# A change to a kernel

A Trainium2 kernel in raw Bass. Each change is traced through the code before it is run; then its result is given, and at the end why.

## The inputs

The reference program's inputs, by name, type and shape:

~~~text
L0_attn_x: float32 [2, 1024, 128]
L0_attn_Wq: float32 [128, 128]
L0_attn_Wk: float32 [128, 128]
L0_attn_Wv: float32 [128, 128]
L0_attn_Wbeta: float32 [128, 32]
L0_attn_bbeta: float32 [32]
L0_attn_Wo: float32 [128, 128]
L0_attn_bo: float32 [128]
L0_attn_ln_gamma: float32 [128]
L0_attn_ln_beta: float32 [128]
L0_ffn_router_w: float32 [8, 128]
L0_ffn_w1: float32 [8, 128, 512]
L0_ffn_w2: float32 [8, 512, 128]
L0_c: float32 [2, 128]
L0_wmod: float32 [128, 768]
~~~

## The kernel

This version passes the check below. Parts that the changes do not touch are left out, as marked.

~~~python
import numpy as np
import concourse.bass as bass
from concourse import mybir
from contextlib import ExitStack
F32 = mybir.dt.float32
BF16 = mybir.dt.bfloat16
U32 = mybir.dt.uint32
ALU = mybir.AluOpType
ACT = mybir.ActivationFunctionType
AX = mybir.AxisListType
P = 128
B, S, DM = 2, 1024, 128
H, DH, C = 16, 8, 2
HC = H * C
ROPE_HALF = DH // 2
NE, FF = 8, 512
TOPK = 2
NTOK = B * S
PAIRS = NTOK * TOPK
# ... lines 20 to 23 left out
TG = 4
GPB = S // (TG * P)
GROUPS = B * GPB
BLK = 32
BPT = P // BLK
# ... lines 29 to 38 left out
GT = TG * P
RW = DM + 2
CM = CAP - 1
CT = CM // P
ARENA = 24064
ROWS = 12 * 512
FA = (CT + 1) // 2
CH = 1 + FA * P
NHALF = [(0, CH), (CH, CAP - CH)]
# ... lines 48 to 57 stand in the diff
    _at += _w
NCONST = _at
WALL = 3 * DM + HC
ROWV = 3 * DM + HC
def constants():
    c = np.zeros((P, NCONST), np.float32)
    p = np.arange(P)
    r, t = p[:, None], p[None, :]
    same = r // BLK == t // BLK
    c[:, COL["ident"]] = np.eye(P)
# ... lines 68 to 79 left out
    c[:, COL["smask"]] = (p // (C * DH))[:, None] == (np.arange(SW) // E1)[None, :]
    c[:, COL["tri"]] = r < t
    c[:, COL["spread"]] = r % (HALF * C) == t // DH
    col = np.arange(TG * 2 * BPT)[None, :] // BPT
    c[:, COL["tile_half"]] = (p // (HALF * C))[:, None] == col
    c[:, COL["blk"]] = (p // BLK)[:, None] == np.arange(BPT)[None, :]
    inv = (1.0 / 10000.0 ** (np.arange(0, DH, 2, dtype=np.float32) / np.float32(DH))).astype(np.float32)
    ang = (np.arange(S, dtype=np.float32)[:, None] * inv[None, :]).astype(np.float32)
    tab = lambda f: np.tile(f(ang).astype(np.float32).reshape(S // P, P, ROPE_HALF).transpose(1, 0, 2).reshape(P, -1), (1, B))
    c[:, COL["cos"]] = tab(np.cos)
# ... lines 90 to 96 stand in the diff
VECTOR_OUT = [g for g in OUT_ORDER if g not in POOL_OUT]
class Event:
    def __init__(self, sem, per, ahead):
        self.sem, self.per, self.ahead = sem, per, per if ahead else 0
    def now(self, step, k=None):
        return step * self.per + (self.ahead + (self.per if k is None else k))
    def before(self, step, k=None):
        assert self.ahead
        return step * self.per + (self.per if k is None else k)
class Part:
    def __init__(self, g, step, lo, hi, banks):
        self.g, self.step, self.lo, self.hi = g, step, lo, hi
        self.n = hi - lo
        self.tiles = range(lo, hi)
        self.T_y, self.T_o, self.T_n, self.T_l, self.T_h = banks
        self.stats = 2 * (2 * lo + 1) if lo else 0
def program(nc, x_d, wall_d, wo_d, rows_d, rwt_d, w1_d, w2_d, ct_d, wmod_d, const_d, bo_d, out_d):
# ... lines 114 to 121 stand in the diff
        return w2_d[bass.ds(e, 1), :, :].rearrange("e (f p) h -> p (e f) h", p=P)
    ctx = ExitStack()
    with ctx:
        def sb(name, shape, dt=F32):
            return ctx.enter_context(nc.sbuf_tensor(name, shape, dt))
        def sem(name):
            return ctx.enter_context(nc.semaphore(name))
        ahead_of = {"dve": [], "act": [], "pe": [], "pool": [], "sp": []}
        def event(name, per, ahead=None):
            e = Event(sem(name), per, ahead)
            if ahead:
                ahead_of[ahead].append(e)
            return e
        const = sb("const", [P, NCONST])
        K = {n: const[:, s] for n, s in COL.items()}
# ... lines 137 to 158 left out
        gate_b = sb("gate_b", [P, B, GPB, DM])
# ... lines 160 to 164 left out
        def carver():
            at = [0]
            def carve(*shape):
                n = int(np.prod(shape))
                v = arena[:, at[0]:at[0] + n]
                at[0] += n
                assert at[0] <= ARENA
                names = "abcd"[:len(shape)]
                return v.rearrange(f"p ({' '.join(names)}) -> p {' '.join(names)}", **dict(zip(names, shape)))
            return carve
        carve = carver()
        X = sb("X", [P, GROUPS, TG * DM])
# ... lines 177 to 226 left out
        row = sb("row", [P, TG, TOPK, RW])
        lg = sb("lg", [P, TG, NE])
        mx = sb("mx", [P, TG, NE])
        ix = sb("ix", [P, TG, NE], U32)
        ef = sb("ef", [P, TG, TOPK])
        oh = sb("oh", [P, TG, TOPK, NE])
        msk = sb("msk", [P, TG, NE], BF16)
        pre = sb("pre", [P, TG + 1, NE], BF16)
        rm = sb("rm", [P, TG, TOPK, NE])
        rk = sb("rk", [P, TG, TOPK])
        ov = sb("ov", [P, TG, TOPK])
# ... lines 238 to 243 stand in the diff
        w0 = sb("w0", [P, TG])
        carve = carver()
        w1t = sb("w1t", [P, 2, FF])
        w2t = sb("w2t", [P, 2, FT, DM])
        xb = carve(2, CT, RW)
        lastx = sb("lastx", [NE, RW])
        last_p = sb("last_p", [P, 2, DM])
# ... lines 251 to 257 stand in the diff
        orow = carve(2, CT, DM)
# ... lines 259 to 264 stand in the diff
        T4 = ps[:, 4, :]
        T5 = ps[:, 5, :]
        T6 = ps[:, 6, :]
# ... lines 268 to 277 left out
        s_filled = sem("dram_filled")
# ... lines 279 to 284 left out
        s_trib = sem("tri_done")
# ... lines 286 to 352 left out
        lg_done = event("logits_done", 1)
        mx_done = event("top_done", TG)
        ix_done = event("top_index", TG)
# ... lines 356 to 368 stand in the diff
        w2_in = [event(f"w2_in{u}", 16) for u in range(2)]
        xb_in = [event(f"xb_in{u}", 16) for u in range(2)]
        s_lastx, s_lastT, s_lastT_sb = sem("last_in"), sem("last_T"), sem("last_T_sb")
        bT_ps = [event(f"slots_T_ps{u}", 1) for u in range(2)]
        bT_done = [event(f"slots_T{u}", 3, "dve") for u in range(2)]
        meta_done = [event(f"slot_meta{u}", 1) for u in range(2)]
        up_ps = [event(f"up_ps{u}", 2 * FT, "pe") for u in range(2)]
        hid_done = [event(f"hidden{u}", 2 * FT, "act") for u in range(2)]
        r_ps = [event(f"rows_ps{u}", CT, "pe") for u in range(2)]
        last_done = [event(f"last_products{u}", FT, "dve") for u in range(2)]
        r_done = [event(f"rows_done{u}", CT + 1, "dve") for u in range(2)]
        osc = [event(f"rows_out{u}", 16 * CT) for u in range(2)]
# ... lines 381 to 388 stand in the diff
        def whole(g):
            return Part(g, g, 0, TG, (T6, T7, T4, T4, T5))
        half_a = Part(GROUPS - 1, GROUPS - 1, 0, TG // 2, (T4, T5, T4, T4, T5))
        half_b = Part(GROUPS - 1, GROUPS, TG // 2, TG, (T6, T7, T6, T6, T7))
        def rope_table(name, g):
            v = K[name].rearrange("p (g t d) -> p g t d", g=GROUPS, t=TG)[:, bass.ds(g, 1), :, :]
# ... lines 395 to 402 stand in the diff
        def apart(eng):
            eng.sem_inc(s_apart, 1)
        def start_ahead(eng, who):
# ... lines 406 to 408 left out
        def _(sp):
            sp.dma_start(X[:, 0].rearrange("p (t c) -> p t c", c=DM), x_v[0]).then_inc(s_x0, 16)
# ... lines 411 to 418 left out
            sp.dma_start(X[:, 1:].rearrange("p g (t c) -> p (g t) c", c=DM),
# ... lines 420 to 422 left out
                sp.dma_start(w1t[:, u, :], w1_v(u)).then_inc(w1_in[u].sem, 16)
                sp.dma_start(w2t[:, u], w2_v(u)).then_inc(w2_in[u].sem, 16)
            sp.wait_ge(s_fillms, 3)
# ... lines 426 to 432 stand in the diff
                sp.sem_inc(rows_left.sem, 1)
            sp.wait_ge(scat.sem, scat.now(GROUPS - 1))
            def slots(e):
                return disp_d[bass.ds(e * CAP, CM), :].rearrange("(p a) c -> p (a c)", a=CT)
            sp.dma_start(xb[:, 0, :, :].rearrange("p a c -> p (a c)"), slots(0)).then_inc(xb_in[0].sem, 16)
            sp.dma_start(lastx[:], disp_d[0:NE * CAP, :].rearrange("(e s) c -> e s c", s=CAP)[:, CM, :]).then_inc(s_lastx, 16)
            sp.dma_start(xb[:, 1, :, :].rearrange("p a c -> p (a c)"), slots(1)).then_inc(xb_in[1].sem, 16)
            def next_slots(u, i):
                sp.wait_ge(bT_ps[u].sem, bT_ps[u].now(i))
                sp.wait_ge(meta_done[u].sem, meta_done[u].now(i))
                sp.dma_start(xb[:, u, :, :].rearrange("p a c -> p (a c)"), slots(i * 2 + (u + 2))).then_inc(xb_in[u].sem, 16)
            def outs_gone(u, i):
                sp.wait_ge(osc[u].sem, osc[u].now(i))
                sp.sem_inc(outs_left[u].sem, 1)
            for i in range(NE // 2 - 1):
# ... lines 448 to 451 left out
                sp.wait_ge(r_ps[0].sem, r_ps[0].now(i))
                sp.dma_start(w2t[:, 0], w2_v(i * 2 + 2)).then_inc(w2_in[0].sem, 16)
                outs_gone(0, i)
                sp.wait_ge(up_ps[1].sem, up_ps[1].now(i))
                sp.dma_start(w1t[:, 1, :], w1_v(i * 2 + 3)).then_inc(w1_in[1].sem, 16)
# ... lines 457 to 467 stand in the diff
                else:
                    sp.wait_ge(s_yo, VECTOR_OUT.index(g) + 1)
                sp.dma_start(out_v[g], yo[:, g]).then_inc(s_out, 16)
            sp.wait_ge(s_out, 16 * GROUPS)
        @block.gpsimd
        def _(pool):
            g_ = nc.gpsimd
            g_.memset(half_neg[:], -0.5).then_inc(s_ms, 1)
            g_.memset(one_neg[:], -1.0).then_inc(s_ms, 1)
            g_.memset(ones_row[:], 1.0).then_inc(s_ms, 1)
            g_.memset(ones_col[:], 1.0).then_inc(s_ms, 1)
            g_.memset(ones_b[:], 1.0).then_inc(s_ms, 1)
            start_ahead(pool, "pool")
            pool.wait_ge(s_ms, 5)
            def inv_std(p, n):
                pool.wait_ge(stats_b.sem, stats_b.now(p.g, p.stats + (n + 1) * (2 * p.n + 1)))
                g_.tensor_tensor(rstd[:, 0, p.lo:p.hi], ve[:, 0, p.lo:p.hi], half_neg[:, 0, p.lo:p.hi], ALU.pow).then_inc(rstd_done.sem, 1)
            def gated_rows(p):
# ... lines 486 to 492 stand in the diff
                pool.wait_ge(prow_done.sem, prow_done.now(p.step))
                apart(pool)
                for t in p.tiles:
                    for k in range(TOPK):
                        pool.indirect_dma_start(disp_d, bass.IndirectOffsetOnAxis(ap=idx[:, t, k:k + 1], axis=0),
                                                row[:, t, k, :], None, bounds_check=ROWS - 1, oob_is_err=False).then_inc(scat.sem, 16)
            def group_table(v, g, tiles=TG):
                return v[:].rearrange("p b g c -> p (b g) c")[:, bass.ds(g, 1), :].to_broadcast([P, tiles, DM])
            def rows_of(v, g):
                return v[:, bass.ds(g, 1), :].rearrange("p g (t c) -> p (g t) c", c=DM)
            def rope_products(g):
                pool.wait_ge(raw_done.sem, raw_done.now(g))
                uv = raw[:, :, 0:2 * DM].rearrange("p t (h r d) -> p t h r d", r=2, d=ROPE_HALF)
                g_.tensor_tensor(m3[:], uv[:, :, :, 0, :], rope_table("sin", g), ALU.mult).then_inc(rope_b.sem, 1)
                g_.tensor_tensor(m4[:], uv[:, :, :, 1, :], rope_table("cos", g), ALU.mult).then_inc(rope_b.sem, 1)
            def residual_bias(g):
# ... lines 509 to 511 left out
                g_.tensor_tensor(x_, x_, group_table(attn_b, g), ALU.add).then_inc(xb_done.sem, 1)
            def query_factors(g):
                pool.wait_ge(ex_done.sem, ex_done.now(g))
                g_.tensor_tensor(fq[:], ex[:, 0:TG * HC].unsqueeze(2).to_broadcast([P, TG * HC, NSUB]),
                                 K["qmask"].unsqueeze(1).to_broadcast([P, TG * HC, NSUB]), ALU.mult).then_inc(fq_done.sem, 1)
            def keys_decayed(g):
                pool.wait_ge(phi_done.sem, phi_done.now(g))
                for t in range(TG):
                    f = ex[:, (2 * TG + t) * HC:(2 * TG + t + 1) * HC].rearrange("p (h c) -> p h c", c=C)
                    g_.tensor_tensor(ks[:, t], phi[:, t, H:2 * H, :].unsqueeze(2).to_broadcast([P, H, C, DH]),
                                     f.unsqueeze(3).to_broadcast([P, H, C, DH]), ALU.mult).then_inc(ks_done.sem, 1)
            def mask_states(g, t):
# ... lines 524 to 526 left out
                else:
                    pool.wait_ge(att_ps.sem, att_ps.before(g, TG - 1 + t))
                pairs = [P, BPT * 2, SW // PW, PW]
                g_.tensor_tensor(sbd[:, t % 2].rearrange("p j a (h w) -> p (j a) h w", w=PW),
                                 state[:, BPT * t:BPT * (t + 1)].rearrange("p j a w -> p (j a) w").unsqueeze(2).to_broadcast(pairs),
                                 K["smask"].rearrange("p (h w) -> p h w", w=PW).unsqueeze(1).to_broadcast(pairs), ALU.mult).then_inc(sbd_done.sem, 1)
# ... lines 533 to 559 left out
            for n, at in enumerate((slice(1, 2), slice(2, GROUPS + 1))):
                pool.wait_ge(stats_a.sem, stats_a.now(0 if n == 0 else GROUPS - 1))
                g_.tensor_tensor(rstd[:, at], ve[:, at], half_neg[:, at], ALU.pow).then_inc(s_rstd, 1)
# ... lines 563 to 568 left out
            residual_bias(0)
            for g in range(GROUPS - 1):
                pool_body(g, True)
# ... lines 572 to 597 stand in the diff
            act.preload_act_table_set("natural_log_exp_and_others")
            start_ahead(act, "act")
            act.wait_ge(s_cs, 1)
            a_.activation(c_e[:], c_s[:], ACT.Exp, scale=-1.0).then_inc(s_ce, 1)
            def rows_of(v, g):
                return v[:, bass.ds(g, 1), :].rearrange("p g (t c) -> p (g t) c", c=DM)
            def normalised(g):
                act.wait_ge(s_shift, 2 if g else 1)
                at = bass.ds(g + 1, 1)
                for t in range(TG):
                    a_.activation(n1[:, t, :], rows_of(X, g)[:, t, :], ACT.Identity, bias=shift[:, at, t],
                                  scale=rstd[:, at, t]).then_inc(n1_done.sem, 1)
            def layer_input(g):
                act.wait_ge(n1T.sem, n1T.now(g))
                act.wait_ge(s_modc_sb, 3)
                a_.activation(hT[:], T4, ACT.Identity, bias=modc[:, 0, bass.ds(g, 1)], scale=modc[:, 1, bass.ds(g, 1)]).then_inc(hT_done.sem, 1)
# ... lines 614 to 622 left out
            def factors(g):
# ... lines 624 to 628 left out
                a_.activation(ex[:], T4[:, 0:3 * TG * HC], ACT.Exp, scale=-1.0).then_inc(ex_done.sem, 1)
                if g:
                    act.wait_ge(st_done.sem, st_done.now(g - 1))
                a_.activation(dec[:], T4[:, 3 * TG * HC:3 * TG * HC + TG * 2 * BPT], ACT.Exp, scale=-1.0).then_inc(dec_done.sem, 1)
# ... lines 633 to 641 left out
            def keys_T(g):
                act.wait_ge(tk.sem, tk.now(g))
                a_.copy(kT[:], T4).then_inc(kT_done.sem, 1)
            def values(g):
# ... lines 646 to 649 left out
                for j in range(BPT):
                    a_.mul(vx[:, :, j, :], v1[:].rearrange("p t h e -> p t (h e)"), K["blk"][:, j:j + 1]).then_inc(vx_done.sem, 1)
# ... lines 652 to 665 left out
            def second_input(p):
                act.wait_ge(n2T.sem, n2T.now(p.step))
                at = bass.ds(p.g, 1)
# ... lines 669 to 745 left out
        def _(dve):
# ... lines 747 to 782 left out
                v_.tensor_tensor(m1[:], uv[:, :, :, 0, :], rope_table("cos", g), ALU.mult).then_inc(rope_a.sem, 1)
                v_.tensor_tensor(m2[:], uv[:, :, :, 1, :], rope_table("sin", g), ALU.mult).then_inc(rope_a.sem, 1)
# ... lines 785 to 816 left out
            def states(g, t, first=False):
                dve.wait_ge(u_ps.sem, u_ps.now(g, t + 1))
                for j in range(BPT):
                    n = BPT * t + j
                    for a in range(2):
# ... lines 822 to 831 left out
                        at = (2 * t + a) * BPT + j
# ... lines 833 to 850 left out
            def own_norm(p):
# ... lines 852 to 854 left out
                for t in p.tiles:
                    v_.scalar_tensor_tensor(z3[:, t, :], p.T_o[:, t * P:(t + 1) * P], mv[:, 0, t, 0:1], ag, ALU.subtract, ALU.mult).then_inc(z3_done.sem, 1)
                dve.wait_ge(rstd_done.sem, rstd_done.now(p.step, 1))
                dve.wait_ge(xb_done.sem, xb_done.now(p.g))
                for t in p.tiles:
                    dve.wait_ge(z3_done.sem, z3_done.now(p.g, t + 1))
                    v_.scalar_tensor_tensor(x2[:, t, :], z3[:, t, :], rstd[:, 0, t:t + 1], rows_of(X, p.g)[:, t, :], ALU.mult, ALU.add).then_inc(x2_done.sem, 1)
            def second_statistics(p):
                layernorm(x2, 0, stats_b.sem, stats_b.now(p.g, p.stats + 2 * p.n + 1), p.lo, p.hi,
                          ready=lambda t: (x2_done.sem, x2_done.now(p.g, t + 1)))
            def second_norm(p):
                dve.wait_ge(rstd_done.sem, rstd_done.now(p.step, 2))
                for t in p.tiles:
                    v_.tensor_scalar(n2[:, t, :], x2[:, t, :], mv[:, 0, t, 0:1], rstd[:, 0, t:t + 1], ALU.subtract, ALU.mult).then_inc(n2_done.sem, 1)
            def choice(p):
                at = slice(p.lo, p.hi)
                dve.wait_ge(lg_ps.sem, lg_ps.now(p.step))
                v_.tensor_copy(lg[:, at], p.T_l[:, 0:TG * NE].rearrange("p (t e) -> p t e", e=NE)[:, at]).then_inc(lg_done.sem, 1)
                dve.wait_ge(lg_done.sem, lg_done.now(p.step))
# ... lines 874 to 880 left out
                v_.tensor_tensor(dl[:, at], mx[:, at, 1], mx[:, at, 0], ALU.subtract).then_inc(dl_done.sem, 1)
                dve.wait_ge(ix_done.sem, ix_done.now(p.g, p.hi))
                v_.tensor_copy(ef[:, at], ix[:, at, 0:TOPK]).then_inc(choice_steps.sem, 1)
                if p.lo == 0:
                    v_.tensor_copy(pre[:, 0, :], pre[:, TG, :]).then_inc(pre_done.sem, 1)
                dve.wait_ge(choice_steps.sem, choice_steps.now(p.step, 1))
                v_.tensor_tensor(oh[:, at], K["iota"].unsqueeze(1).unsqueeze(1).to_broadcast([P, p.n, TOPK, NE]),
                                 ef[:, at].unsqueeze(3).to_broadcast([P, p.n, TOPK, NE]), ALU.is_equal).then_inc(choice_steps.sem, 1)
                dve.wait_ge(choice_steps.sem, choice_steps.now(p.step, 2))
                v_.tensor_tensor(msk[:, at], oh[:, at, 0, :], oh[:, at, 1, :], ALU.add).then_inc(choice_steps.sem, 1)
                dve.wait_ge(choice_steps.sem, choice_steps.now(p.step, 3))
                for t in p.tiles:
                    dve.wait_ge(pre_done.sem, pre_done.now(p.g, t + 1))
                    v_.tensor_tensor(pre[:, t + 1, :], pre[:, t, :], msk[:, t, :], ALU.add).then_inc(pre_done.sem, 1)
            def slot(p):
                at = slice(p.lo, p.hi)
                dve.wait_ge(rk_ps.sem, rk_ps.now(p.step))
# ... lines 898 to 900 left out
                f.then_inc(slot_steps.sem, 1)
                dve.wait_ge(slot_steps.sem, slot_steps.now(p.step, 1))
                v_.tensor_reduce(rk[:, at], rm[:, at], AX.X, ALU.add).then_inc(slot_steps.sem, 1)
                dve.wait_ge(slot_steps.sem, slot_steps.now(p.step, 2))
                v_.tensor_scalar(ov[:, at], rk[:, at], float(CAP), 1e6, ALU.is_ge, ALU.mult).then_inc(slot_steps.sem, 1)
                v_.scalar_tensor_tensor(sl[:, at], ef[:, at], float(CAP), rk[:, at], ALU.mult, ALU.add).then_inc(slot_steps.sem, 1)
                dve.wait_ge(slot_steps.sem, slot_steps.now(p.step, 4))
                dve.wait_ge(rows_left.sem, rows_left.before(p.g))
                v_.tensor_tensor(idx[:, at], sl[:, at], ov[:, at], ALU.add).then_inc(idx_done.sem, 1)
            def weights(p):
                at = slice(p.lo, p.hi)
                dve.wait_ge(de_done.sem, de_done.now(p.step))
                v_.tensor_scalar(dp[:, at], de[:, at], 1.0, None, ALU.add).then_inc(slot_steps.sem, 1)
                dve.wait_ge(slot_steps.sem, slot_steps.now(p.step, 5))
                v_.reciprocal(w0[:, at], dp[:, at]).then_inc(slot_steps.sem, 1)
# ... lines 916 to 922 stand in the diff
                v_.tensor_tensor(x_, x2[:, p.lo:p.hi, :], gh[:, p.lo:p.hi, :], ALU.add).then_inc(base_done.sem, 1)
            def dve_body(g, more):
                n = g + 1
# ... lines 926 to 937 left out
                if more:
                    dve.wait_ge(st_done.sem, st_done.now(g))
                    v_.tensor_scalar(state[:, 0], state[:, 0], K["keep"][:, bass.ds(n, 1)], None, ALU.mult).then_inc(carry_done.sem, 1)
# ... lines 941 to 951 left out
                    states(n, 1)
                    second_norm(whole(g))
                    choice(whole(g))
# ... lines 955 to 961 stand in the diff
                    own_norm(half_a)
                    normed(g, 2)
                    second_statistics(half_a)
# ... lines 965 to 982 left out
            v_.tensor_scalar(c_s[:], c_e[:], 1.0, None, ALU.add).then_inc(s_cs, 1)
# ... lines 984 to 986 left out
            v_.tensor_tensor(c_silu[:], cT[:], c_e[:], ALU.mult).then_inc(s_csilu, 1)
            dve.wait_ge(s_csilu, 1)
            v_.tensor_copy(c_rep[:], c_silu[:].unsqueeze(2).to_broadcast([P, B, P])).then_inc(s_crep, 1)
# ... lines 990 to 999 left out
            v_.tensor_scalar(modc[:, 1:4:2, :], modc[:, 1:4:2, :], 1.0, None, ALU.add).then_inc(s_modc_sb, 1)
            for g in range(1, GROUPS):
                statistics(g)
            clipped_logits(0)
            shifts(2, 2, GROUPS + 1)
            dve.wait_ge(s_const, 16)
            v_.tensor_copy(tri_b[:], K["tri"]).then_inc(s_trib, 1)
# ... lines 1007 to 1013 stand in the diff
            dve.wait_ge(s_modb, 1)
            for b in range(B):
# ... lines 1016 to 1026 left out
            v_.tensor_scalar(gsign[:], gv, 0.0, 2.0, ALU.is_ge, ALU.mult).then_inc(s_gate, 1)
            v_.tensor_scalar(gates[:], gv, -1.0, 0.25, ALU.mult, ALU.max).then_inc(s_gate, 1)
# ... lines 1029 to 1031 left out
            for n in range(2):
                v_.scalar_tensor_tensor(gates[:, :, n, :], gsign[:, :, n, :], -1.0, gabs[:, :, n, :], ALU.add, ALU.mult).then_inc(s_gate, 1)
# ... lines 1034 to 1037 left out
            for out_, j in ((attn_g, 1), (attn_b, 2)):
                v_.tensor_tensor(out_[:], per_group(gates[:, :, 0, :]),
                                 vecs[:, j * DM:(j + 1) * DM].unsqueeze(1).unsqueeze(1).to_broadcast([P, B, GPB, DM]), ALU.mult).then_inc(s_tables, 1)
            v_.tensor_copy(gate_b[:], per_group(gates[:, :, 1, :])).then_inc(s_tables, 1)
# ... lines 1042 to 1044 left out
            def last_slots():
                v_.memset(lastT[:, NE:NE + 1], 0.0).then_inc(s_lastT_sb, 1)
                dve.wait_ge(s_lastT, 1)
                v_.tensor_copy(lastT[:, 0:NE], T6[:, 0:NE]).then_inc(s_lastT_sb, 1)
                dve.wait_ge(s_lastT_sb, 2)
            def slots_T(u, i, e):
                dve.wait_ge(bT_ps[u].sem, bT_ps[u].now(i))
                dve.wait_ge(up_ps[u].sem, up_ps[u].before(i))
                v_.tensor_copy(bT[:, u, 1:513], T4).then_inc(bT_done[u].sem, 1)
                v_.tensor_copy(bT[:, u, 513:CAP], T5[:, 0:P]).then_inc(bT_done[u].sem, 1)
                if isinstance(e, int) and e == 0:
                    last_slots()
                v_.tensor_copy(bT[:, u, 0:1], lastT[:, e:e + 1] if isinstance(e, int) else lastT[:, bass.ds(e, 1)]).then_inc(bT_done[u].sem, 1)
            def slot_meta(u, i):
# ... lines 1059 to 1064 stand in the diff
                for a in range(lo, hi):
                    dve.wait_ge(r_ps[u].sem, r_ps[u].now(i, a + 1))
                    v_.tensor_scalar(orow[:, u, a, :], row_bank(u, a)[:, 0:P], meta[:, u, a, 1:2], None, ALU.mult).then_inc(r_done[u].sem, 1)
            def last_products(u, i):
                dve.wait_ge(w2_in[u].sem, w2_in[u].now(i))
                dve.wait_ge(hid_done[u].sem, hid_done[u].now(i, FT))
                v_.tensor_scalar(last_p[:, u], w2t[:, u, 0, :], hid[:, u, 0, 0:1], None, ALU.mult).then_inc(last_done[u].sem, 1)
                for f in range(1, FT):
                    dve.wait_ge(last_done[u].sem, last_done[u].now(i, f))
                    v_.scalar_tensor_tensor(last_p[:, u], w2t[:, u, f, :], hid[:, u, f, 0:1], last_p[:, u], ALU.mult, ALU.add).then_inc(last_done[u].sem, 1)
# ... lines 1075 to 1110 stand in the diff
            start_ahead(pe, "pe")
            pe.wait_ge(s_vec, 16)
            pe.wait_ge(s_ms, 5)
# ... lines 1114 to 1116 left out
            for n, j in enumerate((0, 1, 3, 4)):
                f = mm(ps[:, 0, n * B:(n + 1) * B], wmod[:, j * DM:(j + 1) * DM], c_silu[:], start=True, stop=True)
# ... lines 1119 to 1121 left out
            def tr(out, in_, **kw):
                return nc.tensor.transpose(out, in_, ident[0:in_.shape[0], 0:in_.shape[0]])
# ... lines 1124 to 1142 left out
            def exponents(g):
# ... lines 1144 to 1146 left out
                mm(T4[:, 448:448 + BPT], rv, K["blk"], start=True, stop=True).then_inc(sum_ps.sem, 1)
# ... lines 1148 to 1214 left out
            def scores(g, t):
                pe.wait_ge(w_done.sem, w_done.now(g, t) if t else w_done.before(g))
                apart(pe)
                def head_groups(w, j, st, mv_, **kw):
                    at = w * P
# ... lines 1220 to 1236 left out
            def output_T(p):
                pe.wait_ge(y_done.sem, y_done.now(p.g, p.hi))
# ... lines 1239 to 1248 left out
            def out_project(p):
                pe.wait_ge(yT_done.sem, yT_done.now(p.step))
# ... lines 1251 to 1259 left out
            def route(p):
                pe.wait_ge(h2T_done.sem, h2T_done.now(p.step))
# ... lines 1262 to 1264 left out
                for t in p.tiles:
                    f = tr(p.T_h[:, t * P:(t + 1) * P], h2T[:, t * P:(t + 1) * P])
                f.then_inc(h2_ps.sem, 1)
            def ranks(p):
                pe.wait_ge(lg_done.sem, lg_done.now(p.step))
                pe.wait_ge(pre_done.sem, pre_done.now(p.g, p.hi + 1))
                rk_o = p.T_l[:, 64 + p.lo * NE:64 + p.hi * NE]
                mm(rk_o, tri_b[:], msk[:, p.lo:p.hi].rearrange("p t e -> p (t e)"), start=True, stop=False)
                mm(rk_o, ones_b[:], pre[:, p.lo:p.hi, :].rearrange("p t e -> p (t e)"), start=False, stop=True).then_inc(rk_ps.sem, 1)
            def pe_body(g, more):
# ... lines 1275 to 1281 stand in the diff
                    project(n)
                attention(g, 1)
                tile_ahead(g, 3)
# ... lines 1285 to 1304 left out
                else:
                    pe.wait_ge(slot_steps.sem, slot_steps.before(g))
                    pe.wait_ge(row_done.sem, row_done.before(g))
# ... lines 1308 to 1325 left out
            pe.wait_ge(s_crep, 1)
            for b in range(B):
                mm(ps[:, 2 + 4 * b, :], c_rep[:, b, :], wmod[:, 0:512], start=True, stop=True)
# ... lines 1329 to 1335 stand in the diff
            decayed_query_T(0)
            pe.wait_ge(s_gate, 2)
            adds(0, 0, first=True)
# ... lines 1339 to 1341 left out
            for g in range(GROUPS - 1):
                pe_body(g, True)
            pe_body(GROUPS - 1, False)
            def slots_T(u, i):
# ... lines 1346 to 1348 left out
                else:
                    pe.wait_ge(bT_done[1].sem, bT_done[1].before(i))
# ... lines 1351 to 1353 left out
            def up(u, i, lo, hi):
                if lo == 0:
                    pe.wait_ge(w1_in[u].sem, w1_in[u].now(i))
                    pe.wait_ge(bT_done[u].sem, bT_done[u].now(i))
                for k in range(lo, hi):
                    f, n = UPS[k]
                    c0, cn = NHALF[n]
                    if k >= 4:
                        pe.wait_ge(hid_done[u].sem, hid_done[u].now(i, k - 3))
                    elif u:
                        pe.wait_ge(hid_done[0].sem, hid_done[0].now(i, 5 + k))
                    else:
                        pe.wait_ge(hid_done[1].sem, hid_done[1].before(i, 5 + k))
                    mm(ps[:, k % 4, 0:cn], w1t[:, u, f * P:(f + 1) * P], bT[:, u, c0:c0 + cn], start=True, stop=True).then_inc(up_ps[u].sem, 1)
            def down(u, i, lo, hi):
                if lo == 0:
# ... lines 1370 to 1376 stand in the diff
                            pe.wait_ge(r_done[0].sem, r_done[0].now(i, made_))
                        else:
                            pe.wait_ge(r_done[1].sem, r_done[1].before(i, made_))
# ... lines 1380 to 1386 stand in the diff
            def expert(u, i, after):
                up(u, i, 0, UPS_A)
                down(u, i, 0, FA)
# ... lines 1390 to 1411 stand in the diff
    from concourse.bass_utils import run_bass_kernel_spmd as _run
    a = {k: np.asarray(v) for k, v in inputs.items()}
    arrays = {
        "x": a["L0_attn_x"],
        "wall": np.concatenate([a["L0_attn_Wq"], a["L0_attn_Wk"], a["L0_attn_Wv"], a["L0_attn_Wbeta"]], axis=1),
        "wo": a["L0_attn_Wo"],
        "rows": np.concatenate([a["L0_attn_bo"], a["L0_attn_ln_gamma"], a["L0_attn_ln_beta"], a["L0_attn_bbeta"]])[None, :],
# ... lines 1419 to 1433 left out
~~~

## The check

Each version is built for the chip and then run in the instruction-level simulator with its race detector on. The run must end, and the outputs must be finite and agree with the reference within bounds. A version can fail by a data race, a semaphore race, a deadlock, NaN or inf, wrong values, a read of memory that it has not written, or a refusal by the build. The simulator fills memory that was never written with NaN and refuses most reads of bytes that still belong to an earlier tile. The race detector takes semaphore waits and drains, with what follows from them, as order. Queue order serves between TensorE's matmuls and transposes, except in the row-tile case below; on another engine it does not order a compute instruction's write after an earlier compute instruction's read, whatever the distance. It also counts as data races, when nothing orders them, two engines on one PSUM bank and 32-partition quadrant, reads included; two matmuls from different row tiles of one tiling mode into one bank and quadrant; and two Pool instructions in which different Q7 cores both read or both write the same 16 partitions, the cores being counted from each operand's start partition. A wait on an engine's compute instruction covers its earlier compute instructions. Most reads of SBUF or PSUM bytes last written under another tensor's name are refused, padding included.

## Change 1, to the kernel above

~~~diff
--- before.py
+++ after.py
@@ -48,10 +48,12 @@
 FT = FF // P
 UPS = [(f, n) for n in range(2) for f in range(FT)]
 UPS_A = FT + 1
-LAST_AT = CT - 2
+def last_at(e):
+    return CT - 2 if e < NE - 1 else FA - 1
 _widths = [("ident", P), ("gk", NSUB * P), ("own", P), ("cq", P), ("ck", P), ("kbias", NSUB),
            ("qmask", NSUB), ("later", P), ("hmask", HG), ("smask", SW), ("tri", P), ("spread", P), ("tile_half", TG * 2 * BPT), ("blk", BPT),
-           ("cos", GROUPS * TG * ROPE_HALF), ("sin", GROUPS * TG * ROPE_HALF), ("keep", GROUPS), ("iota", NE), ("pid", TG * TOPK)]
+           ("cos", GROUPS * TG * ROPE_HALF), ("sin", GROUPS * TG * ROPE_HALF), ("keep", GROUPS), ("iota", NE), ("pid", TG * TOPK), ("to_token", TG * TOPK),
+           ("skip_last", 2)]
 COL, _at = {}, 0
 for _n, _w in _widths:
     COL[_n] = slice(_at, _at + _w)
@@ -90,7 +92,9 @@
     c[:, COL["sin"]] = tab(np.sin)
     c[:, COL["keep"]] = (np.arange(GROUPS) % GPB != 0)[None, :]
     c[:, COL["iota"]] = np.arange(NE)[None, :]
-    c[:, COL["pid"]] = (PAIRS // P) * r + np.arange(TG * TOPK)[None, :]
+    c[:, COL["pid"]] = TG * TOPK * r + np.arange(TG * TOPK)[None, :]
+    c[:, COL["to_token"]] = PAIRS + TG * r + np.arange(TG * TOPK)[None, :] // TOPK - c[:, COL["pid"]]
+    c[:, COL["skip_last"]] = np.where((p == NE - 1)[:, None] == np.array([True, False])[None, :], 1e6, 0.0)
     return c
 OUT_ORDER = list(range(GROUPS))
 POOL_OUT = OUT_ORDER[1::4]
@@ -114,8 +118,9 @@
     x_v = x_d.rearrange("b (g t p) c -> (b g) p t c", t=TG, p=P)
     out_v = out_d.rearrange("b (g t p) c -> (b g) p t c", t=TG, p=P)
     disp_d = nc.dram_tensor("dispatched", [ROWS, RW], F32, kind="Internal").ap()
-    pair_d = nc.dram_tensor("pair_out", [PAIRS, DM], F32, kind="Internal").ap()
-    pair_v = pair_d.rearrange("(p g n) c -> g p (n c)", g=GROUPS, p=P)
+    pair_d = nc.dram_tensor("pair_out", [PAIRS + NTOK, DM], F32, kind="Internal").ap()
+    pair_v = pair_d[0:PAIRS, :].rearrange("(g p n) c -> g p (n c)", g=GROUPS, p=P)
+    token_v = pair_d[PAIRS:PAIRS + NTOK, :].rearrange("(g p n) c -> g p (n c)", g=GROUPS, p=P)
     def w1_v(e):
         return w1_d[bass.ds(e, 1), :, :].rearrange("e p f -> p (e f)")
     def w2_v(e):
@@ -238,6 +243,8 @@
         sl = sb("sl", [P, TG, TOPK])
         idx = sb("idx", [P, TG, TOPK], U32)
         pid = sb("pid", [P, TG, TOPK])
+        to_tok = sb("to_tok", [P, TG, TOPK])
+        shifted = sb("shifted", [P, TG, TOPK])
         dl = sb("dl", [P, TG])
         de = sb("de", [P, TG])
         dp = sb("dp", [P, TG])
@@ -251,7 +258,7 @@
         ones_col = sb("ones_col", [P, 1])
         lastT = sb("lastT", [P, NE + 1])
         lastO = sb("lastO", [P, NE])
-        lastR = sb("lastR", [NE, DM])
+        lastR = sb("lastR", [NE, 2, DM])
         bT = carve(2, CAP)
         hid = carve(2, FT, CAP)
         meta = sb("meta", [P, 2, CT, 2])
@@ -259,6 +266,15 @@
         yb = carve(GROUPS, TG, TOPK, DM)
         ys = carve(GROUPS, TG, DM)
         yo = carve(GROUPS, TG, DM)
+        yt = carve(GROUPS, TG, DM)
+        row_gate = carve(CT, DM)
+        gate_d = carve(DM)
+        last_gate = carve(DM)
+        row_id = sb("row_id", [P, CT])
+        second = sb("second", [P, CT])
+        last_id = sb("last_id", [NE, 1])
+        last_b = sb("last_b", [NE, 1])
+        last_idx = sb("last_idx", [NE, 2], U32)
         ps = ctx.enter_context(nc.psum_tensor("ps", [P, 8, 512], F32))
         S_ps = ps[:, 0:NHG, 0:P]
         D_ps = ps[:, 0:NHG, P:2 * P]
@@ -356,13 +372,13 @@
         choice_steps = event("choice_steps", 3)
         pre_done = event("prefix_done", TG + 1)
         rk_ps = event("rank_ps", 1)
-        slot_steps = event("slot_steps", 6, "dve")
+        slot_steps = event("slot_steps", 7, "dve")
         idx_done = event("slot_index", 1)
         dl_done = event("logit_gap", 1)
         de_done = event("gap_exp", 1)
         wrow_done = event("row_weights", 2)
         prow_done = event("row_ids", 1)
-        pid_next = event("ids_next", 1)
+        pid_next = event("ids_next", 2)
         scat = event("dispatched_rows", 16 * TG * TOPK)
         rows_left = event("rows_left", 1, "sp")
         w1_in = [event(f"w1_in{u}", 16) for u in range(2)]
@@ -381,8 +397,11 @@
         outs_left = [event(f"outs_left{u}", 1, "sp") for u in range(2)]
         s_lastO, s_lastR, s_lastS = sem("last_out_T"), sem("last_out_rows"), sem("last_rows_out")
         s_yb = [sem(f"pairs_in{g}") for g in range(GROUPS)]
-        s_ys, s_yg, s_yo = sem("pairs_sum"), sem("pairs_gated"), sem("out_ready")
-        s_pys, s_pyg, s_pyo = sem("pool_pairs_sum"), sem("pool_pairs_gated"), sem("pool_out_ready")
+        s_yt = [sem(f"tokens_in{g}") for g in range(GROUPS)]
+        s_rowgate = sem("gates_of_last_expert")
+        s_prep = sem("last_rows_prepared")
+        s_ys, s_yo = sem("pairs_combined"), sem("out_ready")
+        s_pys, s_pyo = sem("pool_pairs_combined"), sem("pool_out_ready")
         s_out = sem("out_written")
         def made(n, a):
             return 2 * (n - 1) + a + 1
@@ -395,8 +414,8 @@
             return v.rearrange("p g t d -> p (g t) d").unsqueeze(2).to_broadcast([P, TG, 2 * H, ROPE_HALF])
         def row_bank(u, a):
             return ps[:, 6 + (u * CT + a) % 2, :]
-        def rows_made(a):
-            return a + 1 + (a > LAST_AT)
+        def rows_made(e, a):
+            return a + 1 + (a > last_at(e))
         def output_gate(g):
             return gate_b[:].rearrange("p b g c -> p (b g) c")[:, g:g + 1, :].to_broadcast([P, TG, DM])
         block = ctx.enter_context(nc.Block())
@@ -426,7 +445,7 @@
             for n in range(12):
                 sp.dma_start(disp_d[512 * n:512 * n + 512, :].rearrange("(p a) c -> p (a c)", a=4),
                               fill[:].rearrange("p a c -> p (a c)")).then_inc(s_filled, 16)
-            for n in range(4):
+            for n in range((PAIRS + NTOK) // 1024):
                 sp.dma_start(pair_d[1024 * n:1024 * n + 1024, :].rearrange("(p a) c -> p (a c)", a=8), zero[:]).then_inc(s_filled, 16)
             for g in range(GROUPS - 1):
                 sp.wait_ge(scat.sem, scat.now(g))
@@ -457,11 +476,14 @@
                 sp.wait_ge(r_ps[1].sem, r_ps[1].now(i))
                 sp.dma_start(w2t[:, 1], w2_v(i * 2 + 3)).then_inc(w2_in[1].sem, 16)
                 outs_gone(1, i)
-            for u in range(2):
-                sp.wait_ge(osc[u].sem, osc[u].now(NE // 2 - 1))
+            sp.wait_ge(osc[0].sem, osc[0].now(NE // 2 - 1))
             sp.wait_ge(s_lastS, 16)
             for g in range(GROUPS):
                 sp.dma_start(yb[:, g].rearrange("p t k c -> p (t k c)"), pair_v[g]).then_inc(s_yb[g], 16)
+            sp.wait_ge(osc[1].sem, osc[1].now(NE // 2 - 1))
+            sp.wait_ge(s_lastS, 32)
+            for g in OUT_ORDER:
+                sp.dma_start(yt[:, g].rearrange("p t c -> p (t c)"), token_v[g]).then_inc(s_yt[g], 16)
             for g in OUT_ORDER:
                 if g in POOL_OUT:
                     sp.wait_ge(s_pyo, POOL_OUT.index(g) + 1)
@@ -486,7 +508,7 @@
                 pool.wait_ge(row_done.sem, row_done.now(p.step, 1))
                 g_.tensor_tensor(gh[:, p.lo:p.hi], row[:, p.lo:p.hi, 0, 0:DM], group_table(gate_b, p.g, p.n), ALU.mult).then_inc(gh_done.sem, 1)
             def dispatch(p):
-                pool.wait_ge(s_filled, 16 * 16)
+                pool.wait_ge(s_filled, 16 * 18)
                 pool.wait_ge(row_done.sem, row_done.now(p.step))
                 pool.wait_ge(idx_done.sem, idx_done.now(p.step))
                 pool.wait_ge(wrow_done.sem, wrow_done.now(p.step))
@@ -572,26 +594,35 @@
             pool_body(GROUPS - 1, False)
             def rows_out(u, i, lo, hi):
                 for a in range(lo, hi):
-                    pool.wait_ge(r_done[u].sem, r_done[u].now(i, rows_made(a)))
+                    pool.wait_ge(r_done[u].sem, r_done[u].now(i, rows_made(2 * i + u, a)))
                     apart(pool)
                     pool.indirect_dma_start(pair_d, bass.IndirectOffsetOnAxis(ap=meta[:, u, a, 0:1].bitcast(U32), axis=0),
-                                            orow[:, u, a, :], None, bounds_check=PAIRS - 1, oob_is_err=False).then_inc(osc[u].sem, 16)
+                                            orow[:, u, a, :], None, bounds_check=PAIRS + NTOK - 1, oob_is_err=False).then_inc(osc[u].sem, 16)
             for i in range(NE // 2 - 1):
                 rows_out(0, i, 0, CT)
                 rows_out(1, i, 0, CT)
             rows_out(0, NE // 2 - 1, 0, CT)
-            rows_out(1, NE // 2 - 1, 0, CT - 1)
-            pool.wait_ge(s_lastR, 2)
-            pool.indirect_dma_start(pair_d, bass.IndirectOffsetOnAxis(ap=lastx[:, DM:DM + 1].bitcast(U32), axis=0),
-                                    lastR[:], None, bounds_check=PAIRS - 1, oob_is_err=False).then_inc(s_lastS, 16)
-            rows_out(1, NE // 2 - 1, CT - 1, CT)
+            def last_rows_out(n):
+                pool.wait_ge(s_prep, 3)
+                pool.wait_ge(s_lastR, n + 1)
+                apart(pool)
+                pool.indirect_dma_start(pair_d, bass.IndirectOffsetOnAxis(ap=last_idx[:, n:n + 1], axis=0),
+                                        lastR[:, n, :], None, bounds_check=PAIRS + NTOK - 1, oob_is_err=False).then_inc(s_lastS, 16)
+            last_rows_out(0)
+            rows_out(1, NE // 2 - 1, 0, FA)
+            last_rows_out(1)
+            rows_out(1, NE // 2 - 1, FA, CT)
             for n, g in enumerate(POOL_OUT):
                 pool.wait_ge(s_yb[g], 16)
                 g_.tensor_tensor(ys[:, g], yb[:, g, :, 0, :], yb[:, g, :, 1, :], ALU.add).then_inc(s_pys, 1)
-                pool.wait_ge(s_pys, n + 1)
-                g_.tensor_tensor(ys[:, g], ys[:, g], output_gate(g), ALU.mult).then_inc(s_pyg, 1)
-                pool.wait_ge(s_pyg, n + 1)
-                g_.tensor_tensor(yo[:, g].rearrange("p t c -> p (t c)"), ys[:, g].rearrange("p t c -> p (t c)"), X[:, g], ALU.add).then_inc(s_pyo, 1)
+                pool.wait_ge(s_pys, 3 * n + 1)
+                g_.tensor_tensor(ys[:, g], ys[:, g], output_gate(g), ALU.mult).then_inc(s_pys, 1)
+                pool.wait_ge(s_pys, 3 * n + 2)
+                g_.tensor_tensor(ys[:, g].rearrange("p t c -> p (t c)"), ys[:, g].rearrange("p t c -> p (t c)"), X[:, g], ALU.add).then_inc(s_pys, 1)
+            for n, g in enumerate(POOL_OUT):
+                pool.wait_ge(s_pys, 3 * n + 3)
+                pool.wait_ge(s_yt[g], 16)
+                g_.tensor_tensor(yo[:, g], ys[:, g], yt[:, g], ALU.add).then_inc(s_pyo, 1)
         @block.scalar
         def _(act):
             a_ = nc.scalar
@@ -916,7 +947,10 @@
                 dve.wait_ge(slot_steps.sem, slot_steps.now(p.step, 6))
                 v_.tensor_copy(row[:, at, 0, DM + 1], w0[:, at]).then_inc(wrow_done.sem, 1)
                 v_.tensor_tensor(row[:, at, 1, DM + 1], w0[:, at], de[:, at], ALU.mult).then_inc(wrow_done.sem, 1)
-                v_.tensor_copy(row[:, at, :, DM:DM + 1].bitcast(U32).rearrange("p t k o -> p t (k o)"), pid[:, at]).then_inc(prow_done.sem, 1)
+                v_.scalar_tensor_tensor(shifted[:, at], ef[:, at], float(NE - 1), to_tok[:, at], ALU.is_equal, ALU.mult).then_inc(slot_steps.sem, 1)
+                dve.wait_ge(slot_steps.sem, slot_steps.now(p.step, 7))
+                v_.tensor_tensor(row[:, at, :, DM:DM + 1].bitcast(U32).rearrange("p t k o -> p t (k o)"), shifted[:, at], pid[:, at],
+                                 ALU.add).then_inc(prow_done.sem, 1)
             def residual(p):
                 dve.wait_ge(gh_done.sem, gh_done.now(p.step))
                 x_ = rows_of(X, p.g)[:, p.lo:p.hi, :]
@@ -955,7 +989,8 @@
                     slot(whole(g))
                     weights(whole(g))
                     dve.wait_ge(prow_done.sem, prow_done.now(g))
-                    v_.tensor_scalar(pid[:], pid[:], float(TG * TOPK), None, ALU.add).then_inc(pid_next.sem, 1)
+                    v_.tensor_scalar(pid[:], pid[:], float(GT * TOPK), None, ALU.add).then_inc(pid_next.sem, 1)
+                    v_.tensor_scalar(to_tok[:], to_tok[:], float(-GT), None, ALU.add).then_inc(pid_next.sem, 1)
                     dve.wait_ge(pid_next.sem, pid_next.now(g))
                     residual(whole(g))
                 else:
@@ -1007,7 +1042,8 @@
             v_.tensor_copy(later_b[:], K["later"]).then_inc(s_trib, 1)
             v_.tensor_copy(ident_b[:], ident).then_inc(s_trib, 1)
             v_.tensor_copy(pid[:], K["pid"].rearrange("p (t k) -> p t k", k=TOPK)).then_inc(s_trib, 1)
-            dve.wait_ge(s_trib, 4)
+            v_.tensor_copy(to_tok[:], K["to_token"].rearrange("p (t k) -> p t k", k=TOPK)).then_inc(s_trib, 1)
+            dve.wait_ge(s_trib, 5)
             rope_products(0)
             block_rates(0)
             rotated(0)
@@ -1059,6 +1095,31 @@
                 dve.wait_ge(xb_in[u].sem, xb_in[u].now(i))
                 dve.wait_ge(outs_left[u].sem, outs_left[u].before(i))
                 v_.tensor_copy(meta[:, u], xb[:, u, :, DM:RW]).then_inc(meta_done[u].sem, 1)
+            def last_indices():
+                dve.wait_ge(s_lastx, 16)
+                v_.tensor_copy(last_id[:], lastx[:, DM:DM + 1].bitcast(U32)).then_inc(s_prep, 1)
+                dve.wait_ge(s_prep, 1)
+                for n in range(2):
+                    v_.tensor_tensor(last_idx[:, n:n + 1], last_id[:], K["skip_last"][0:NE, n:n + 1], ALU.add).then_inc(s_prep, 1)
+                v_.tensor_scalar(last_b[:], last_id[:], float(PAIRS + NTOK // B), None, ALU.is_ge).then_inc(s_prep, 1)
+                v_.tensor_tensor(gate_d, gate_b[:, 1, 0, :], gate_b[:, 0, 0, :], ALU.subtract).then_inc(s_prep, 1)
+                v_.memset(lastO[:], 0.0).then_inc(s_prep, 1)
+                dve.wait_ge(s_prep, 6)
+                v_.scalar_tensor_tensor(last_gate[0:NE], gate_d[0:NE], last_b[:], gate_b[0:NE, 0, 0, :], ALU.mult, ALU.add).then_inc(s_prep, 1)
+            def row_gates():
+                dve.wait_ge(meta_done[1].sem, meta_done[1].now(NE // 2 - 1))
+                v_.tensor_copy(row_id[:], meta[:, 1, :, 0].bitcast(U32)).then_inc(s_rowgate, 1)
+                dve.wait_ge(s_rowgate, 1)
+                v_.tensor_scalar(second[:], row_id[:], float(PAIRS + NTOK // B), None, ALU.is_ge).then_inc(s_rowgate, 1)
+                dve.wait_ge(s_rowgate, 2)
+                for a in range(CT):
+                    v_.scalar_tensor_tensor(row_gate[:, a, :], gate_d, second[:, a:a + 1], gate_b[:, 0, 0, :], ALU.mult, ALU.add).then_inc(s_rowgate, 1)
+            def gated_rows_of_last(i, lo, hi):
+                for a in range(lo, hi):
+                    dve.wait_ge(s_rowgate, a + 3)
+                    dve.wait_ge(r_ps[1].sem, r_ps[1].now(i, a + 1))
+                    v_.scalar_tensor_tensor(orow[:, 1, a, :], row_bank(1, a)[:, 0:P], meta[:, 1, a, 1:2], row_gate[:, a, :],
+                                            ALU.mult, ALU.mult).then_inc(r_done[1].sem, 1)
             def rows(u, i, lo, hi):
                 if lo == 0:
                     dve.wait_ge(meta_done[u].sem, meta_done[u].now(i))
@@ -1075,36 +1136,47 @@
             def last_out(u, i):
                 at = i * 2 + u
                 v_.tensor_copy(lastO[:, at:at + 1] if isinstance(i, int) else lastO[:, bass.ds(at, 1)],
-                               row_bank(u, LAST_AT)[:, P:P + 1]).then_inc(r_done[u].sem, 1)
+                               row_bank(u, last_at(at))[:, P:P + 1]).then_inc(r_done[u].sem, 1)
             def expert(u, i, after):
                 last_products(u, i)
                 rows(u, i, 0, FA)
                 if after:
                     slot_meta(*after[:2])
                     slots_T(*after)
-                rows(u, i, FA, LAST_AT + 1)
+                rows(u, i, FA, CT - 1)
                 last_out(u, i)
             slots_T(0, 0, 0)
             slot_meta(0, 0)
+            last_indices()
             for i in range(NE // 2 - 1):
                 expert(0, i, (1, i, i * 2 + 1))
-                rows(0, i, LAST_AT + 1, CT)
+                rows(0, i, CT - 1, CT)
                 expert(1, i, (0, i + 1, i * 2 + 2))
-                rows(1, i, LAST_AT + 1, CT)
+                rows(1, i, CT - 1, CT)
             i = NE // 2 - 1
             expert(0, i, (1, i, NE - 1))
-            rows(0, i, LAST_AT + 1, CT)
-            expert(1, i, None)
+            rows(0, i, CT - 1, CT)
+            row_gates()
             dve.wait_ge(s_lastO, 1)
-            v_.tensor_scalar(lastR[:], T4[0:NE, 0:P], lastx[:, DM + 1:RW], None, ALU.mult).then_inc(s_lastR, 2)
-            rows(1, i, LAST_AT + 1, CT)
+            v_.tensor_scalar(lastR[:, 0, :], T4[0:NE, 0:P], lastx[:, DM + 1:RW], None, ALU.mult).then_inc(s_lastR, 1)
+            last_products(1, i)
+            gated_rows_of_last(i, 0, FA)
+            last_out(1, i)
+            dve.wait_ge(s_lastO, 2)
+            dve.wait_ge(s_prep, 7)
+            v_.scalar_tensor_tensor(lastR[:, 1, :], T5[0:NE, 0:P], lastx[:, DM + 1:RW], last_gate[0:NE], ALU.mult, ALU.mult).then_inc(s_lastR, 1)
+            gated_rows_of_last(i, FA, CT)
             for n, g in enumerate(VECTOR_OUT):
                 dve.wait_ge(s_yb[g], 16)
                 v_.tensor_tensor(ys[:, g], yb[:, g, :, 0, :], yb[:, g, :, 1, :], ALU.add).then_inc(s_ys, 1)
-                dve.wait_ge(s_ys, n + 1)
-                v_.tensor_tensor(ys[:, g], ys[:, g], output_gate(g), ALU.mult).then_inc(s_yg, 1)
-                dve.wait_ge(s_yg, n + 1)
-                v_.tensor_tensor(yo[:, g].rearrange("p t c -> p (t c)"), ys[:, g].rearrange("p t c -> p (t c)"), X[:, g], ALU.add).then_inc(s_yo, 1)
+                dve.wait_ge(s_ys, 3 * n + 1)
+                v_.tensor_tensor(ys[:, g], ys[:, g], output_gate(g), ALU.mult).then_inc(s_ys, 1)
+                dve.wait_ge(s_ys, 3 * n + 2)
+                v_.tensor_tensor(ys[:, g].rearrange("p t c -> p (t c)"), ys[:, g].rearrange("p t c -> p (t c)"), X[:, g], ALU.add).then_inc(s_ys, 1)
+            for n, g in enumerate(VECTOR_OUT):
+                dve.wait_ge(s_ys, 3 * n + 3)
+                dve.wait_ge(s_yt[g], 16)
+                v_.tensor_tensor(yo[:, g], ys[:, g], yt[:, g], ALU.add).then_inc(s_yo, 1)
         @block.tensor
         def _(pe):
             mm = nc.tensor.matmul
@@ -1275,7 +1347,7 @@
                 n = g + 1
                 tile_ahead(g, 2)
                 if more:
-                    pe.wait_ge(slot_steps.sem, slot_steps.before(g))
+                    pe.wait_ge(slot_steps.sem, slot_steps.before(g, 6))
                     pe.wait_ge(row_done.sem, row_done.before(g))
                     norm_T(n)
                     logit_bias()
@@ -1329,7 +1401,7 @@
                 f = mm(ps[:, 3 + 4 * b, 0:256], c_rep[:, b, :], wmod[:, 512:768], start=True, stop=True)
             f.then_inc(s_modb, 1)
             pe.wait_ge(s_small, 32)
-            pe.wait_ge(s_trib, 4)
+            pe.wait_ge(s_trib, 5)
             exponents(0)
             query_T(0)
             key_T(0)
@@ -1370,7 +1442,7 @@
                     pe.wait_ge(w2_in[u].sem, w2_in[u].now(i))
                 for a in range(lo, hi):
                     if a >= 2:
-                        pe.wait_ge(r_done[u].sem, r_done[u].now(i, rows_made(a - 2)))
+                        pe.wait_ge(r_done[u].sem, r_done[u].now(i, rows_made(2 * i + u, a - 2)))
                     else:
                         made_ = CT + (a if a + 1 < 2 else 1)
                         if u:
@@ -1380,7 +1452,7 @@
                     for f in range(FT):
                         pe.wait_ge(hid_done[u].sem, hid_done[u].now(i, UPS.index((f, int(a >= FA))) + 1))
                         m = mm(row_bank(u, a)[:, 0:P], hid[:, u, f, 1 + a * P:1 + (a + 1) * P], w2t[:, u, f, :], start=(f == 0), stop=(f == FT - 1))
-                    if a == LAST_AT:
+                    if a == last_at(2 * i + u):
                         pe.wait_ge(last_done[u].sem, last_done[u].now(i))
                         m = mm(row_bank(u, a)[:, P:P + 1], last_p[:, u], ones_col[:], start=True, stop=True)
                     m.then_inc(r_ps[u].sem, 1)
@@ -1390,22 +1462,28 @@
                 if after:
                     slots_T(*after)
                 up(u, i, UPS_A, len(UPS))
-                down(u, i, FA, LAST_AT + 1)
+                down(u, i, FA, CT - 1)
             slots_T(0, 0)
             pe.wait_ge(s_lastx, 16)
             tr(T6[:, 0:NE], lastx[:, 0:DM]).then_inc(s_lastT, 1)
             for i in range(NE // 2 - 1):
                 expert(0, i, (1, i))
-                down(0, i, LAST_AT + 1, CT)
+                down(0, i, CT - 1, CT)
                 expert(1, i, (0, i + 1))
-                down(1, i, LAST_AT + 1, CT)
+                down(1, i, CT - 1, CT)
             i = NE // 2 - 1
             expert(0, i, (1, i))
-            down(0, i, LAST_AT + 1, CT)
-            expert(1, i, None)
-            down(1, i, LAST_AT + 1, CT)
-            pe.wait_ge(r_done[1].sem, r_done[1].now(i, rows_made(LAST_AT) + 1))
+            down(0, i, CT - 1, CT)
+            up(1, i, 0, 1)
+            pe.wait_ge(r_done[0].sem, r_done[0].now(i, rows_made(NE - 2, CT - 2) + 1))
             tr(T4[0:NE, 0:P], lastO[:]).then_inc(s_lastO, 1)
+            up(1, i, 1, UPS_A)
+            down(1, i, 0, FA)
+            up(1, i, UPS_A, len(UPS) - 1)
+            pe.wait_ge(r_done[1].sem, r_done[1].now(i, rows_made(NE - 1, FA - 1) + 1))
+            tr(T5[0:NE, 0:P], lastO[:]).then_inc(s_lastO, 1)
+            up(1, i, len(UPS) - 1, len(UPS))
+            down(1, i, FA, CT)
 _OUT = ((B, S, DM), "float32")
 def kernel(**inputs):
     import concourse.bacc as _bacc
~~~

### Trace

1. Hunks in order.
- `LAST_AT` becomes `last_at(e)`; constants `to_token` and `skip_last` are added; `pid` is rebased.
- `pair_d` grows to `PAIRS + NTOK` rows, with `pair_v` and `token_v`.
- New buffers: `to_tok`, `shifted`, `lastR` with two planes, arena carves `yt`, `row_gate`, `gate_d`, `last_gate`, and small `row_id`, `second`, `last_id`, `last_b`, `last_idx`.
- `slot_steps` goes to 7 and `pid_next` to 2; new `s_yt`, `s_rowgate`, `s_prep`; `s_ys` and `s_pys` count three per group.
- SP: six zero fills, two-phase reads of `pair_d`, waits on `s_lastS` at 16 and 32.
- Pool: `16 * 18`, two `last_rows_out` scatters, a split final combine.
- DVE: shifted ids, `last_indices`, `row_gates`, gated rows of expert 7.
- PE: two transposes of `lastO`, into T4 and T5.

2. Shapes. `bT[:, u, 513:CAP]` takes 128 columns, so CAP = 641, CT = 5, FA = 3. GPB = 2, GROUPS = 4, PAIRS = 4096, NTOK = 2048. Hence `last_at` is 3 for experts 0 to 6 and 2 for expert 7.

3. Ids. `pid` = 8r + n, plus 1024 per group, matches `(g p n)` with n = 8. `to_tok` starts at 4096 + 4r + n//2 - pid. The token id rises 512 per group and the pair id 1024, so the difference falls 512, which is `-GT`. `token_v` has n = 4, so group g, partition r, tile t is row 4096 + 512g + 4r + t. The second batch begins at 5120, as `float(PAIRS + NTOK // B)` says. Expert 7's rows all go to the token part; their pair rows keep the zero fill. The arithmetic is right.

4. Order of `shifted` and `to_tok`. Could group 1's write of `shifted` overtake group 0's read? DVE waits `prow_done.now(g)` before updating `pid`, so that read is complete. The to_tok update gives `pid_next` its second count, and `pid_next.now(g)` is 2(g+1). The halves of group 3 use disjoint slices. Closed.

5. `slot_steps`. The seven increments are rm, rk, ov, sl, dp, w0, shifted. `before(g, 6)` is 7g + 6, the previous step's w0. The unprinted neighbours of `before(g)` now need the seventh, which follows the sixth on DVE with no foreign wait between. No cycle there.

6. Fill count: 12 + 6 = 18 DMAs, equal to `16 * 18`. The id placed in empty slots is in a line left out; whether it exceeds the new bound 6143 cannot be read here.

7. Arena: 1300 + 1282 + 5128 + 1280 + 4096 + 2048 + 2048 + 2048 + 640 + 128 + 128 = 20126, under 24064. Do the early `gate_d` writes meet a first-phase reader? The first carves are left out. DVE waits `s_lastx`, which SP issues after all scatters of group 3 have landed, and those follow the group work they depend on. The printed lines show no remaining reader.

8. `last_indices`. `s_prep` counts: last_id 1, last_idx 2 and 3, last_b 4, gate_d 5, memset 6, last_gate 7. Pool waits 3, the final DVE use waits 7. Column 0 of `skip_last` drops partition 7, column 1 drops the others. The memset gives column 7 of `lastO` a value before the first transpose. `last_out` for expert 0 follows the wait for 6. Closed.

9. `row_gates`: 1, 2, then 3 + a, and `a + 3` matches. Its read of `gate_d` sits behind the wait for 6.

10. PSUM at expert 7. Row banks are 6 + (5 + a) % 2: 7, 6, 7, 6, 7. Row 2 and its last column share bank 7 with row 4. `rows_made(7, 2)` is 3, which does not cover `last_out`, the fourth increment. Does PE write row 4 while DVE reads column P? PE passes `rows_made(NE - 1, FA - 1) + 1` = 4 before the T5 transpose, which precedes `down(1, i, FA, CT)`. That closes it. T4 and T5 are free since `up(1, i, 0, 1)` waits `bT_done[1]`.

11. Deadlock at the tail. PE does up 0, then waits `r_done[0]` = 5 of the step, supplied by DVE's `last_out(0, 3)`. DVE then waits `s_lastO` 1, supplied next. `last_products(1, 3)` needs four hidden tiles, from ups 0 to 3, which PE issues before `down`. PE then waits four `r_done[1]`, which DVE gives after three rows. No cycle.

12. SP's first phase. Expert 1, 3 and 5 rows are covered by `outs_gone(1, i)` for i = 0 to 2, expert 6 by `osc[0]`. The overlap of `yb` reads with expert 7's scatters touches rows below 4096 against rows above, disjoint in actual addresses.

13. `s_lastS`. SP has `sp.wait_ge(s_lastS, 16)` and later 32. Both `last_rows_out(0)` and `last_rows_out(1)` do `.then_inc(s_lastS, 16)`. Does anything hold the second DMA until the first has landed, or until SP has passed 16? Pool, after issuing the first, runs `rows_out(1, 3, 0, FA)`, whose waits are on `r_done[1]`. It then waits `s_lastR` at 2, set by DVE after `s_lastO` 2, set by PE after `r_done[1]`. None of these waits on `s_lastS`, on SP past this point, or on the first scatter's completion. `apart` only increments a semaphore.

14. So both DMAs may be in flight together. The Trainium skill's page on DMA bandwidth and descriptors states that two in-flight DMAs sharing one semaphore can satisfy an earlier threshold with the later one's engine increments, and that DMAs on one queue are not ordered in completion. The wait for 16 can therefore be met by the second scatter's increments, in whole or in part. SP would then read pair rows that `last_rows_out(0)` has not written. The wait for 32 is a total and is sound.

15. Comparison with the other shared DMA semaphores: `osc[u]` is waited at whole rounds, with the next round held by `outs_left` through `slot_meta`. `s_yb` and `s_yt` have one semaphore per group. `s_out` and `s_filled` are waited at totals. Only `s_lastS` has an intermediate threshold with unordered increments.

16. Final combine. `3n + 1`, `3n + 2`, `3n + 3` match three increments per group on each engine, and `s_yo` counts groups in `VECTOR_OUT` order. Values come out as pairs times gate, plus X, plus gated token rows.

17. Weighing: arithmetic, banks and engine waits hold. The ambiguous wait at `s_lastS` 16 exists in the ordering whatever the timing, so the detector should report it; the possible stale read of `pair_d` follows from it and ranks second. The unseen fill id is a smaller doubt. The forecast is a semaphore race.

Verdict before the run: it fails with a semaphore race (chance of passing: 14 in 100).

### Result

The version failed with a semaphore race.

~~~text
SemaphoreRace: Pool (I-646) increments semaphore 240:last_rows_out from 16 to 32 and is not ordered after SP (I-154)'s wait for it >= 16, which can be met by Pool (I-625) (incremented it to 16) and also by this update: on hardware the wait may pass after either.
~~~

## Trying a fix

Steps 13 and 14 found it: Pool (I-646), `last_rows_out(1)`, can help SP (I-154) pass 16 on semaphore 240 in place of Pool (I-625), `last_rows_out(0)`. Pool must wait for the first scatter's 16 before issuing the second; this needs no further semaphore.

~~~diff
--- before.py
+++ after.py
@@ -611,4 +611,5 @@
             last_rows_out(0)
             rows_out(1, NE // 2 - 1, 0, FA)
+            pool.wait_ge(s_lastS, 16)
             last_rows_out(1)
             rows_out(1, NE // 2 - 1, FA, CT)
~~~

The second increment now follows every increment that SP's wait for 16 counts, so it cannot stand in for one of them. The first scatter needs nothing from later Pool work, hence no cycle. Counts and space stay as they are. The remaining risk is a fault hidden behind this one: the early `yb` reads beside expert 7's scatters, or the fill id in left-out lines. Step 12's disjoint rows speak for a pass. Chance of passing: 80 in 100.

The patched version passed the check.

The run confirms that with `pool.wait_ge(s_lastS, 16)` before `last_rows_out(1)` the check finds nothing more; it was not run on a chip. The patch cures the fault, since the second scatter is issued only once the first has landed. It gives up their overlap, and Pool's last two `rows_out` rows queue behind the wait. Different semaphores for the two scatters, say the existing `osc[0].sem` for the first with SP's last wait on it raised by 16, would mend it too, with no wait in Pool.

## Why change 1 failed

For a wait for at least a count, an increment that it did not count is safe when ordered after the wait, or after the increments that it counted; this one was ordered after neither. The message asks for the first order, and the patch supplies the second. The kernel before the change had one increment of `s_lastS` and one wait, for its total.

A chip is exposed too. The Trainium skill's page on DMA says that increments from two in-flight DMAs on one semaphore can pass the earlier threshold before the earlier data has landed, so SP could read pair rows still holding the zero fill.

The trace in hindsight. Steps 13 and 14 decided it, and step 15 sets the one unsafe threshold apart from the DMA semaphores that it lists.

Step 5 speaks only of unprinted waits on `before(g)`, but one is printed and unchanged, `pe.wait_ge(slot_steps.sem, slot_steps.before(g))` under an `else`; it now needs the seventh increment, and the patched version passes with it. Recounted: CAP 641, CT 5, arena 20126, fill count 18, `r_done[0]` 5 and `r_done[1]` 4 at the two transposes.

Steps 6 and 7 rested partly on left-out lines: the id in empty slots and the first carves' readers. The patched version keeps both and passes, which settles them for the simulator's run. It also keeps the early `yb` reads of step 12. The stale read ranked second was not reported; the patch removes it too, since 16 on `s_lastS` now means that the first scatter has landed.

To carry over. When a change gives a DMA semaphore a second increment and has a wait for the first alone, look for an order that puts the second DMA's issue after that wait or after the first DMA's completion; without either, only the total is a sound threshold.
